# A change to a kernel

A Trainium2 kernel in raw Bass. Each change is traced through the code before it is run; then its result is given, and at the end why.

## The inputs

From the reference program:

~~~python
kernel_name = 'mk_vit_tower_d1_tok_img768_r4_45f281'
~~~

The reference program's inputs, by name, type and shape:

~~~text
x: float32 [32, 3, 64, 64]
L0_tok_W: float32 [192, 768]
L0_tok_b: float32 [192]
L0_attn_W_in: float32 [192, 768]
L0_attn_b_in: float32 [768]
L0_attn_conv_w: float32 [384, 1, 4]
L0_attn_conv_b: float32 [384]
L0_attn_W_x: float32 [384, 32]
L0_attn_b_x: float32 [32]
L0_attn_W_dt: float32 [384, 384]
L0_attn_b_dt: float32 [384]
L0_attn_W_out: float32 [384, 192]
L0_attn_b_out: float32 [192]
L0_ffn_ln1_w: float32 [192]
L0_ffn_ln1_b: float32 [192]
L0_ffn_ln2_w: float32 [192]
L0_ffn_ln2_b: float32 [192]
L0_ffn_attn_qkv_w: float32 [192, 576]
L0_ffn_attn_qkv_b: float32 [576]
L0_ffn_attn_proj_w: float32 [192, 192]
L0_ffn_attn_proj_b: float32 [192]
L0_ffn_w_g: float32 [192, 8]
L0_ffn_exp_fc_w: float32 [8, 192, 768]
L0_ffn_exp_fc_b: float32 [8, 1, 768]
L0_ffn_exp_proj_w: float32 [8, 768, 192]
L0_ffn_exp_proj_b: float32 [8, 1, 192]
~~~

## The kernel

This version passes the check below. Parts that the changes do not touch are left out, as marked.

~~~python
from contextlib import ExitStack
import numpy as np
import concourse.bass as bass
from concourse import mybir
from concourse.alu_op_type import AluOpType as ALU
F32 = mybir.dt.float32
BF16 = mybir.dt.bfloat16
I32 = mybir.dt.int32
ACT = mybir.ActivationFunctionType
AX_X = mybir.AxisListType.X
P = 128
B, T = 32, 16
N = B * T
NT = N // P
BT = P // T
D = 192
HALF = D // 2
PIX = 768
KP = PIX // P
PIECES = 6
INNER = 384
KI = INNER // P
S = 8
SS = S * S
TAPS = 4
HEADS, DH = 12, 16
HH = HEADS // 2
PAIR = 2 * DH
PAIRS = HALF // PAIR
E, TOPK = 8, 2
CAP = 160
CAP += CAP % 2
assert CAP == int(TOPK * 1.25 * N / E)
M2 = CAP // 2
QUAD = 4
REST = CAP - P
assert REST * QUAD == P
HB = 5
F = 768
KF = F // P
J = TOPK * NT
EPS = 1e-5
NEG = -1.0e30
ZERO = 256
WIN = INNER + S
PP_BIN, PP_CW, PP_CB, PP_FCB = 0, KI, KI + KI * TAPS, 2 * KI + KI * TAPS
PP_W = PP_FCB + E * KF
QP_L1W, QP_L1B, QP_L2W, QP_L2B, QP_QB, QP_KB, QP_W = 0, 2, 4, 6, 8, 10, 12
SP_DT, SP_C, SP_Z, SP_W = 0, 1, 2, 3
C_ID, C_TRI, C_ONE = 0, P, 2 * P
C_CM = 3 * P
C_TOKEN = C_CM + T
C_SLOT = C_TOKEN + NT * E * 3
C_BF = C_SLOT + CAP
C_HM = C_BF
C_BM = C_HM + 2
C_CHOICE = C_BM + 2
C_SEL = C_CHOICE + J * E
C_HALF = C_SEL + P
C_HOLE = C_HALF + 2 * NT
C_NHOLE = C_HOLE + E + E // QUAD
C_W = C_NHOLE + E + E // QUAD
PARTS = 3
NOWHERE = 1000.0
OUTPUTS = []
for e in range(E):
    OUTPUTS.append((e, e))
    if e % QUAD == QUAD - 1:
        OUTPUTS.append((e - QUAD + 1, e))
WARM = (6, 24, 4, 8, 6, 20, 4, 12, 6)
def constants():
    c = np.zeros((P, C_W), np.float32)
    p = np.arange(P)
    c[:, C_ID:C_ID + P] = np.eye(P)
    c[:, C_TRI:C_TRI + P] = p[:, None] < p[None, :]
    c[:, C_ONE:C_ONE + P] = 1.0
    c[:HALF, C_CM:C_CM + T] = np.where(np.arange(T)[None, :] <= (p[:HALF] % T)[:, None], 0.0, NEG)
    c[:, C_BM:C_BM + 2] = p[:, None] // T % 2 == np.arange(2)[None, :]
    c[:, C_HM:C_HM + 2] = c[:, C_BM:C_BM + 2] * DH ** -0.5
    token = c[:, C_TOKEN:C_TOKEN + NT * E * 3].reshape(P, NT, E, 3)
    token[..., 0] = p[:, None, None]
    token[..., 1] = 1.0
    token[..., 2] = np.arange(NT)[None, :, None] * P
    c[:, C_TOKEN:C_TOKEN + NT * E * 3] = token.reshape(P, -1)
    c[:, C_SLOT:C_SLOT + CAP] = np.arange(CAP)
    c[:, C_CHOICE:C_CHOICE + J * E] = np.tile(np.arange(E), J)
    hole = J * P + np.arange(len(OUTPUTS))[None, :] * P + p[:, None]
    c[:, C_HOLE:C_HOLE + len(OUTPUTS)] = hole
    c[:, C_NHOLE:C_NHOLE + len(OUTPUTS)] = -hole
    c[:S, C_SEL + SS:C_SEL + 2 * SS] = np.arange(SS)[None, :] // S == np.arange(S)[:, None]
    c[:, C_HALF:C_HALF + 2 * NT] = -0.5
    return c
def vit_block(nc, patches, tok_w, w_in, w_z, w_state, w_out, qkv_w, proj_w, gate_w, fc_w, pj_w,
              pp, qp, sp_par, rows, pj_b, consts, out):
    ctx = ExitStack()
    with ctx:
        def sb(name, shape, dt=F32):
            return ctx.enter_context(nc.sbuf_tensor(name, shape, dt))
        def sem(name):
            return ctx.enter_context(nc.semaphore(name))
        choice_out = nc.dram_tensor("choice_out", (J * P + len(OUTPUTS) * P, D), F32).ap()
        bank = [ctx.enter_context(nc.psum_tensor(f"bank{i}", [P, 512], F32)) for i in range(8)]
        cst = sb("cst", [P, C_W])
        cstb = sb("cstb", [P, C_BF], BF16)
        ppt = sb("ppt", [P, PP_W])
        qpt = sb("qpt", [HALF, QP_W])
        spt = sb("spt", [P, SP_W])
        row = sb("row", [P, 4, D])
        pjb = sb("pjb", [P, E + E // QUAD, D])
        pat = sb("pat", [P, KP, N])
        tokw = sb("tokw", [P, KP, D])
# ... lines 112 to 116 left out
        projw = sb("projw", [HALF, 2, D])
# ... lines 118 to 124 left out
        xp = sb("xp", [P, NT, D])
        x1 = sb("x1", [P, NT, D])
# ... lines 127 to 130 left out
        xT = sb("xT", [HALF, 2, N])
        conv = sb("conv", [P, 2, KI, N])
        xc = sb("xc", [P, KI, N])
# ... lines 134 to 141 left out
        kT = sb("kT", [HALF, 2, N])
        hid = sb("hid", [P, HB, KF, CAP])
        flat_hid = hid[:, :, :, :].rearrange("p b f s -> p (b f s)")
        qx = flat_hid[0:HALF, 0:4 * N].rearrange("p (c b a q) -> p c b a q", c=2, b=B, a=2)
        px = flat_hid[:, 4 * N:4 * N + NT * HEADS * 2 * T].rearrange("p (t h a q) -> p t h a q", t=NT, h=HEADS, a=2)
        v = sb("v", [P, NT, HEADS, DH + 1])
        nmax = sb("nmax", [HALF, 2, B])
        prob = xc[0:HALF, 0:2, :]
        den = sb("den", [P, NT, HEADS])
        o = tokw[:, 0:NT, :]
        oT = kT
        top = sb("top", [P, NT, 8])
        chosen = sb("chosen", [P, NT, 8], mybir.dt.uint32)
        hotb = sb("hotb", [P, J, E], BF16)
# ... lines 156 to 174 left out
        ident = cst[:, C_ID:C_ID + P]
        hmask = cst[0:HALF, C_HM:C_HM + 2]
        bmask = cst[:, C_BM:C_BM + 2]
# ... lines 178 to 182 left out
        in_pjb = sem("in_pjb")
        zeros_ready, zero_rows = sem("zeros_ready"), sem("zero_rows")
        cstb_ready = sem("cstb_ready")
        tok_acc, ln_T, xz_acc, st_acc, ssm_acc, qk_acc, v_acc, s_acc, p_T, o_acc, o_T, x1_acc = (sem(n) for n in (
            "tok_acc", "ln_T", "xz_acc", "st_acc", "ssm_acc", "qk_acc", "v_acc", "s_acc", "p_T", "o_acc", "o_T",
            "x1_acc"))
        lg_acc, pos_acc, xb_acc, fc_acc, pj_acc = (sem(n) for n in ("lg_acc", "pos_acc", "xb_acc", "fc_acc", "pj_acc"))
        ln_ready, xT_act, xT_dve, conv_in, conv_out, xc_ready, small_ready = (sem(n) for n in (
            "ln_ready", "xT_act", "xT_dve", "conv_in", "conv_out", "xc_ready", "small_ready"))
        sz_ready, xrep_ready, decay_ready, g_ready, hb_ready, h_ready = (sem(n) for n in (
            "sz_ready", "xrep_ready", "decay_ready", "g_ready", "hb_ready", "h_ready"))
        qx_act, qx_dve, kT_ready, v_ready, shifted, prob_ready, px_ready, o_ready, oT_act, oT_dve = (
            sem(n) for n in ("qx_act", "qx_dve", "kT_ready", "v_ready", "shifted", "prob_ready", "px_ready",
                             "o_ready", "oT_act", "oT_dve"))
        xpb_ready, h2_ready, base_ready, gap_ready, wgt_ready, hotb_ready, put_ready, oh_ready = (sem(n) for n in (
            "xpb_ready", "h2_ready", "base_ready", "gap_ready", "wgt_ready", "hotb_ready", "put_ready",
            "oh_ready"))
# ... lines 200 to 202 left out
        gathered = [sem(f"gathered{t}") for t in range(NT)]
        dve_step, pool_step = sem("dve_step"), sem("pool_step")
        ln_pool, x1_ready, put_sum = sem("ln_pool"), sem("x1_ready"), sem("put_sum")
        ones_ready, var_ready, rstd_ready = sem("ones_ready"), sem("var_ready"), sem("rstd_ready")
        block = ctx.enter_context(nc.Block())
        @block.sync
        def _(sync):
            for i in range(PIECES):
                k = slice(i * KP // PIECES, (i + 1) * KP // PIECES)
                sync.dma_start(pat[:, k, :], patches[:, k, :]).then_inc(in_tok[i], 16)
            sync.dma_start(win[:], w_in).then_inc(in_ssm, 16)
            sync.dma_start(winz[:], w_z).then_inc(in_ssm, 16)
            sync.dma_start(wst[:], w_state).then_inc(in_ssm, 16)
            sync.dma_start(wout[:], w_out).then_inc(in_ssm, 16)
            sync.dma_start(qkvw[:], qkv_w).then_inc(in_attn, 16)
            sync.dma_start(projw[:], proj_w).then_inc(in_attn, 16)
            sync.dma_start(gatew[:], gate_w).then_inc(in_attn, 16)
            sync.wait_ge(zeros_ready, 1)
            sync.dma_start(choice_out[0:J * P, :].rearrange("(p n) d -> p (n d)", p=P).rearrange(
                "p (r z) -> p r z", z=ZERO), zeros[:].unsqueeze(1).to_broadcast([P, J * D // ZERO, ZERO])).then_inc(
                    zero_rows, 16)
            for e in range(E):
                sync.dma_start(fcw[:, e, :, :], fc_w[:, e, :, :]).then_inc(in_fc[e], 16)
                sync.dma_start(pjw[:, e, :, :], pj_w[:, e, :, :]).then_inc(in_pj[e], 16)
            sync.wait_ge(scattered, 16 * len(OUTPUTS))
            for t in range(NT):
                sync.dma_start(got[:, t:J:NT, :], choice_out[0:J * P, :].rearrange("(j p) d -> p j d", p=P)[
                    :, t:J:NT, :]).then_inc(gathered[t], 16)
            for t in range(NT):
                sync.wait_ge(res_ready, t + 1)
                sync.dma_start(out[t * P:(t + 1) * P, :], h2[:, t, :]).then_inc(stored, 16)
            sync.wait_ge(stored, 16 * NT)
        @block.gpsimd
        def _(pool):
            steps = [0]
            def step(ins):
                steps[0] += 1
                ins.then_inc(pool_step, 1)
                pool.wait_ge(pool_step, steps[0])
            nc.gpsimd.memset(zeros[:], 0.0).then_inc(zeros_ready, 1)
            nc.gpsimd.memset(v[:, :, :, DH:DH + 1], 1.0).then_inc(ones_ready, 1)
            def rstd_of(n, width):
                pool.wait_ge(var_ready, n)
                nc.gpsimd.tensor_tensor(rstd[:, 0:width], ve[:, 0:width], cst[:, C_HALF:C_HALF + width],
                                        ALU.pow).then_inc(rstd_ready, 1)
            def rows_of_last_tile(src, to, factor):
                nc.gpsimd.tensor_scalar(to[:, NT - 1, :], src[:, NT - 1, :], mv[:, NT - 1, 0:1],
                                        rstd[:, factor * NT + NT - 1:factor * NT + NT], ALU.subtract,
                                        ALU.mult).then_inc(ln_pool, 1)
            pool.wait_ge(in_cst, 16)
            rstd_of(1, NT)
            pool.wait_ge(rstd_ready, 1)
            rows_of_last_tile(h, xh, 0)
            pool.wait_ge(in_rows, 16)
            pool.wait_ge(ln_ready, NT - 1)
            pool.wait_ge(ln_pool, 1)
            nc.gpsimd.tensor_tensor(h[:], h[:], row[:, 1:2, :].to_broadcast([P, NT, D]), ALU.add).then_inc(hb_ready, 1)
            rstd_of(2, 2 * NT)
            pool.wait_ge(rstd_ready, 2)
            rows_of_last_tile(h2, xh, 0)
            for t in range(NT):
                ins = nc.gpsimd.tensor_scalar(xp[:, t, :], h2[:, t, :], mv[:, t, 0:1], rstd[:, NT + t:NT + t + 1],
                                              ALU.subtract, ALU.mult)
            step(ins)
            nc.gpsimd.tensor_tensor(xp[:], xp[:], row[:, 3:4, :].to_broadcast([P, NT, D]), ALU.add).then_inc(xpb_ready, 1)
            rstd_of(3, NT)
            pool.wait_ge(rstd_ready, 3)
            rows_of_last_tile(x1, xh, 0)
            pool.wait_ge(part_act, 1)
            nc.gpsimd.tensor_tensor(left, xh[:], parts[:, 0, :, :], ALU.subtract).then_inc(part_pool, 1)
            pool.wait_ge(part_act, 2)
            pool.wait_ge(part_pool, 1)
            nc.gpsimd.tensor_tensor(parts[:, 2, :, :], left, parts[:, 1, :, :], ALU.subtract).then_inc(part_pool, 1)
            nc.gpsimd.tensor_tensor(h2[:], h2[:], x1[:], ALU.add).then_inc(base_ready, 1)
            pool.wait_ge(zero_rows, 16)
            for n in range(len(OUTPUTS)):
                pool.wait_ge(put_ready, n + 1)
                pool.wait_ge(y_ready, n + 1)
                nc.gpsimd.indirect_dma_start(
                    out=choice_out, out_offset=bass.IndirectOffsetOnAxis(ap=put[:, n:n + 1], axis=0),
                    in_=y_rows[:, n, :], in_offset=None).then_inc(scattered, 16)
        @block.scalar
        def _(act):
            for i in range(PIECES):
                k = slice(i * KP // PIECES, (i + 1) * KP // PIECES)
                act.dma_start(tokw[:, k, :], tok_w[:, k, :]).then_inc(in_tok[i], 16)
            act.dma_start(cst[:], consts).then_inc(in_cst, 16)
            act.dma_start(ppt[:], pp).then_inc(in_small, 16)
            act.dma_start(qpt[:], qp).then_inc(in_small, 16)
            act.dma_start(spt[:], sp_par).then_inc(in_small, 16)
            act.dma_start(row[:], rows.partition_broadcast(P)).then_inc(in_rows, 16)
            act.dma_start(pjb[:, 0:E, :], pj_b.partition_broadcast(P)).then_inc(in_pjb, 16)
            for e in range(E):
# ... lines 296 to 300 left out
            act.wait_ge(ln_T, 1)
            nc.scalar.activation(xT[:, 0, :], bank[4][0:HALF, :], ACT.Copy).then_inc(xT_act, 1)
            act.wait_ge(bcw_ready, 1)
            for m in range(KI):
                act.wait_ge(xz_acc, m + 1)
                nc.scalar.activation(conv[:, 0, m, :], bank[(6 + m) % 8][:], ACT.Identity,
                                     bias=ppt[:, PP_BIN + m:PP_BIN + m + 1]).then_inc(conv_in, 1)
                own = PP_CW + m * TAPS + TAPS - 1
                nc.scalar.activation(conv[:, 1, m, :], bank[(6 + m) % 8][:], ACT.Identity, scale=ppt[:, own:own + 1],
                                     bias=bcw[:, m:m + 1]).then_inc(conv_in, 1)
            act.wait_ge(xz_acc, KI + 1)
            nc.scalar.activation(sz[:], bank[1][0:SS, :], ACT.Silu, bias=spt[0:SS, SP_Z:SP_Z + 1]).then_inc(sz_ready, 1)
            for m in range(KI):
                act.wait_ge(conv_out, m + 1)
                nc.scalar.activation(xc[:, m, :], conv[:, 1, m, :], ACT.Silu,
                                     bias=ppt[:, PP_CB + m:PP_CB + m + 1]).then_inc(xc_ready, 1)
            act.wait_ge(st_acc, 1)
            nc.scalar.activation(xrep[SS:2 * SS, :], bank[4][SS:2 * SS, :], ACT.Copy).then_inc(xrep_ready, 1)
            act.wait_ge(st_acc, 2)
            act.wait_ge(small_ready, 2)
            nc.scalar.activation(decay[:], bank[2][0:SS, :], ACT.Sigmoid, scale=-1.0, bias=ndtb[:]).then_inc(decay_ready, 1)
            act.wait_ge(ln_T, 3)
            nc.scalar.activation(xT[:, 0, :], bank[1][0:HALF, :], ACT.Identity, scale=qpt[:, QP_L1W:QP_L1W + 1],
                                 bias=qpt[:, QP_L1B:QP_L1B + 1]).then_inc(xT_act, 1)
            act.wait_ge(qk_acc, 1)
            act.wait_ge(small_ready, 2)
            for a in range(2):
                nc.scalar.activation(qx[:, 0, :, a, :], bank[3][0:HALF, :].rearrange("p (b q) -> p b q", b=B),
                                     ACT.Identity, scale=hmask[:, a:a + 1], bias=qbm[:, a:a + 1]).then_inc(qx_act, 1)
            for c in range(2):
                act.wait_ge(qk_acc, c + 3)
                nc.scalar.activation(kT[:, c, :], bank[5 + c][0:HALF, :], ACT.Identity,
                                     bias=qpt[:, QP_KB + c:QP_KB + c + 1]).then_inc(kT_ready, 1)
            for c in range(2):
                act.wait_ge(shifted, c + 1)
                nc.scalar.activation(prob[:, c, :], prob[:, c, :], ACT.Exp).then_inc(prob_ready, 1)
            act.wait_ge(o_T, 1)
            nc.scalar.activation(oT[:, 0, :], bank[3][0:HALF, :], ACT.Copy).then_inc(oT_act, 1)
            act.wait_ge(ln_T, 5)
            nc.scalar.activation(xT[:, 0, :], bank[1][0:HALF, :], ACT.Identity, scale=qpt[:, QP_L2W:QP_L2W + 1],
                                 bias=qpt[:, QP_L2B:QP_L2B + 1]).then_inc(xT_act, 1)
            act.wait_ge(ln_ready, 3 * (NT - 1))
            act.wait_ge(ln_pool, 3)
            nc.scalar.activation(parts[:, 0, :, :], xh[:], ACT.Copy).then_inc(part_act, 1)
            act.wait_ge(part_pool, 1)
            nc.scalar.activation(parts[:, 1, :, :], left, ACT.Copy).then_inc(part_act, 1)
            act.wait_ge(gap_ready, 1)
            for k in range(TOPK):
                nc.scalar.activation(wgt[:, k * NT:(k + 1) * NT], gap[:], ACT.Sigmoid,
                                     scale=(1.0, -1.0)[k]).then_inc(wgt_ready, 1)
            for e in range(E):
                for m in range(2):
# ... lines 353 to 357 left out
                    for n in range(KF // 2):
                        f = m * KF // 2 + n
                        nc.scalar.activation(
                            hid[:, e % HB, f, :], bank[2 * (e % 2) + m][:, n * CAP:(n + 1) * CAP], ACT.Gelu,
                            bias=ppt[:, PP_FCB + e * KF + f:PP_FCB + e * KF + f + 1]).then_inc(hid_ready, 1)
        @block.tensor
        def _(pe):
            mm = nc.tensor.matmul
            def keep_warm(to, n):
                for _ in range(n):
                    mm(to[:], zeros_b[:, 0:P], zeros_b[:], start=True, stop=True)
            def transpose_halves(to, src, signal, ready):
                for c in range(2):
                    for t in range(NT):
                        if c == 0:
                            ready(t)
                        ins = nc.tensor.transpose(to[c][0:HALF, t * P:(t + 1) * P], src[:, t, c * HALF:(c + 1) * HALF],
                                                  ident)
                    ins.then_inc(signal, 1)
            def normalised(n):
                def ready(t):
                    if t < NT - 1:
                        pe.wait_ge(ln_ready, n * (NT - 1) + t + 1)
                    else:
                        pe.wait_ge(ln_pool, n + 1)
                return ready
# ... lines 384 to 411 left out
            pe.wait_ge(xc_ready, 1)
            mm(bank[4][:], cst[0:S, C_SEL:C_SEL + P], xc[0:S, 0, :], start=True, stop=True).then_inc(st_acc, 1)
            for k in range(KI):
                pe.wait_ge(xc_ready, k + 1)
                ins = mm(bank[2][:], wst[:, k, 0:2 * SS], xc[:, k, :], start=(k == 0), stop=(k == KI - 1))
            ins.then_inc(st_acc, 1)
            for k in range(KI):
                ins = mm(bank[3][0:SS, :], wst[:, k, 2 * SS:3 * SS], xc[:, k, :], start=(k == 0), stop=(k == KI - 1))
            ins.then_inc(st_acc, 1)
            keep_warm(bank[0], WARM[4])
            pe.wait_ge(g_ready, 1)
            for t in range(NT):
                mm(bank[(5 + t) % 8][:, 0:D], cz[:, t * P:(t + 1) * P], wout[:], start=True, stop=True).then_inc(ssm_acc, 1)
            keep_warm(bank[3], WARM[5])
            transpose_halves((bank[1], bank[2]), xh, ln_T, normalised(1))
# ... lines 427 to 430 left out
            for kind in range(2):
                for c in range(2):
                    at = kind * D + c * HALF
                    for k in range(2):
                        ins = mm(bank[3 + 2 * kind + c][0:HALF, :], qkvw[:, k, at:at + HALF], xT[:, k, :],
                                 start=(k == 0), stop=(k == 1))
                    ins.then_inc(qk_acc, 1)
            for t in range(NT):
                for k in range(2):
                    ins = mm(bank[(7, 0)[t // 2]][:, (t % 2) * D:(t % 2 + 1) * D], xT[:, k, t * P:(t + 1) * P],
                             qkvw[:, k, 2 * D:3 * D], start=(k == 0), stop=(k == 1))
                ins.then_inc(v_acc, 1)
            pe.wait_ge(cstb_ready, 1)
            for c in range(2):
                mm(bank[1 + c][0:HALF, :], cstb[0:HALF, C_ID:C_ID + HALF],
                   cstb[0:HALF, C_CM:C_CM + T].unsqueeze(1).to_broadcast([HALF, B, T]), start=True, stop=False,
                   skip_group_check=True)
                pe.wait_ge((qx_act, qx_dve)[c], 2)
                pe.wait_ge(kT_ready, c + 1)
                for b in range(B):
                    for i in range(PAIRS):
                        r = slice(i * PAIR, (i + 1) * PAIR)
                        ins = mm(bank[1 + c][r, b * T:(b + 1) * T], qx[r, c, b, :, :].rearrange("p h q -> p (h q)"),
                                 kT[r, c, b * T:(b + 1) * T], start=False, stop=(b == B - 1), skip_group_check=True,
                                 tile_position=(i * PAIR, i * PAIR))
                ins.then_inc(s_acc, 1)
            for c in range(2):
                pe.wait_ge(prob_ready, c + 1)
                for t in range(NT):
                    ins = nc.tensor.transpose(bank[3 + t][:, c * HALF:(c + 1) * HALF], prob[:, c, t * P:(t + 1) * P],
                                              ident[0:HALF, 0:HALF])
                    if c == 1:
                        ins.then_inc(p_T, 1)
            pe.wait_ge(ones_ready, 1)
            pe.wait_ge(v_ready, NT)
            for t in range(NT):
                pe.wait_ge(px_ready, t + 1)
                for hd in range(HEADS):
                    for i in range(P // PAIR):
                        r = slice(i * PAIR, (i + 1) * PAIR)
                        ins = mm(bank[(7 + t) % 8][r, hd * (DH + 1):(hd + 1) * (DH + 1)],
                                 px[r, t, hd, :, :].rearrange("p b q -> p (b q)"), v[r, t, hd, :], start=True, stop=True,
                                 tile_position=(i * PAIR, i * PAIR))
                ins.then_inc(o_acc, 1)
            transpose_halves((bank[3], bank[4]), o, o_T, lambda t: pe.wait_ge(o_ready, t + 1))
            pe.wait_ge(oT_act, 1)
            pe.wait_ge(oT_dve, 1)
            for t in range(NT):
                for k in range(2):
                    ins = mm(bank[(5 + t) % 8][:, 0:D], oT[:, k, t * P:(t + 1) * P], projw[:, k, :],
                             start=(k == 0), stop=(k == 1))
                ins.then_inc(x1_acc, 1)
            keep_warm(bank[3], WARM[7])
            transpose_halves((bank[1], bank[2]), xh, ln_T, normalised(2))
            pe.wait_ge(xT_act, 3)
            pe.wait_ge(xT_dve, 3)
# ... lines 487 to 525 left out
            def hidden(e):
                pe.wait_ge(xbT_ready, 2 * (e + 1))
                pe.wait_ge(in_fc[e], 16)
                if e >= 2:
                    pe.wait_ge(hid_ready, KF * (e - 1))
                for f in range(KF):
                    to = bank[2 * (e % 2) + f // (KF // 2)][:, f % (KF // 2) * CAP:(f % (KF // 2) + 1) * CAP]
                    for c in range(2):
                        ins = mm(to, fcw[:, e, c, f * P:(f + 1) * P], xbT[:, e % 2, c, :], start=(c == 0), stop=(c == 1))
                    if f % (KF // 2) == KF // 2 - 1:
                        ins.then_inc(fc_acc, 1)
# ... lines 537 to 567 left out
        def _(dve):
            V = nc.vector
            steps, sums = [0], [0]
            def step(ins):
                steps[0] += 1
                ins.then_inc(dve_step, 1)
                dve.wait_ge(dve_step, steps[0])
            norms = [0]
            def layer_norm(src, to, both=False, added=None):
                for t in range(NT):
                    if added:
                        added(t)
                    ins = V.bn_stats(st[:, t, :], src[:, t, :])
                step(ins)
                for t in range(NT):
                    ins = V.bn_aggr(mv[:, t, :], st[:, t, :])
                step(ins)
                if both:
                    V.tensor_scalar(ve[:, 0:NT], mv[:, :, 1], 1.0 + EPS, EPS * EPS, ALU.mult, ALU.add)
                    V.tensor_scalar(ve[:, NT:2 * NT], mv[:, :, 1], EPS, None, ALU.add).then_inc(var_ready, 1)
                else:
                    V.tensor_scalar(ve[:, 0:NT], mv[:, :, 1], EPS, None, ALU.add).then_inc(var_ready, 1)
                norms[0] += 1
                dve.wait_ge(rstd_ready, norms[0])
                for t in range(NT - 1):
                    V.tensor_scalar(to[:, t, :], src[:, t, :], mv[:, t, 0:1], rstd[:, t:t + 1],
                                    ALU.subtract, ALU.mult).then_inc(ln_ready, 1)
            dve.wait_ge(in_rows, 16)
            def add_b(t):
                dve.wait_ge(tok_acc, t + 1)
                V.tensor_tensor(h[:, t, :], bank[t][:, 0:D], row[:, 0, :], ALU.add).then_inc(h_ready, 1)
                dve.wait_ge(h_ready, t + 1)
# ... lines 600 to 619 left out
            dve.wait_ge(xrep_ready, 1)
            dve.wait_ge(st_acc, 2)
            V.scalar_tensor_tensor(bx[:], bank[2][SS:2 * SS, :], spt[SS:2 * SS, SP_DT:SP_DT + 1], xrep[SS:2 * SS, :],
                                   ALU.add, ALU.mult)
            dve.wait_ge(decay_ready, 1)
            step(V.memset(decay[:].rearrange("p (b t) -> p b t", b=B)[:, :, 0:1], 0.0))
            step(V.tensor_tensor_scan(hs, decay[:], bx[:], 0.0, ALU.mult, ALU.add))
            dve.wait_ge(st_acc, 3)
            dve.wait_ge(sz_ready, 1)
            step(V.scalar_tensor_tensor(cz[:], bank[3][0:SS, :], spt[0:SS, SP_C:SP_C + 1], sz[:], ALU.add, ALU.mult))
            V.tensor_tensor(cz[:], hs, cz[:], ALU.mult).then_inc(g_ready, 1)
            dve.wait_ge(hb_ready, 1)
            def add_ssm(t):
                dve.wait_ge(ssm_acc, t + 1)
                V.tensor_tensor(h2[:, t, :], bank[(5 + t) % 8][:, 0:D], h[:, t, :], ALU.add).then_inc(h2_ready, 1)
                dve.wait_ge(h2_ready, t + 1)
            layer_norm(h2, xh, both=True, added=add_ssm)
            dve.wait_ge(ln_T, 4)
            V.tensor_scalar(xT[:, 1, :], bank[2][0:HALF, :], qpt[:, QP_L1W + 1:QP_L1W + 2], qpt[:, QP_L1B + 1:QP_L1B + 2],
                            ALU.mult, ALU.add).then_inc(xT_dve, 1)
            dve.wait_ge(qk_acc, 2)
            for a in range(2):
                V.tensor_scalar(qx[:, 1, :, a, :], bank[4][0:HALF, :].rearrange("p (b q) -> p b q", b=B),
                                qpt[:, QP_QB + 1:QP_QB + 2], hmask[:, a:a + 1], ALU.add, ALU.mult).then_inc(qx_dve, 1)
            for t in range(NT):
                dve.wait_ge(v_acc, 2 * (t // 2) + 2)
                V.tensor_tensor(v[:, t, :, 0:DH], bank[(7, 0)[t // 2]][:, (t % 2) * D:(t % 2 + 1) * D].rearrange(
                    "p (h d) -> p h d", h=HEADS), row[:, 2, :].rearrange("p (h d) -> p h d", h=HEADS),
                    ALU.add).then_inc(v_ready, 1)
            for c in range(2):
                dve.wait_ge(s_acc, c + 1)
                scores = bank[1 + c][0:HALF, :].rearrange("p (b k) -> p b k", b=B)
                step(V.tensor_reduce(nmax[:, c, :], scores, AX_X, ALU.max))
                V.tensor_tensor(prob[:, c, :].rearrange("p (b k) -> p b k", b=B), scores,
                                nmax[:, c, :].unsqueeze(2).to_broadcast([HALF, B, T]), ALU.subtract).then_inc(shifted, 1)
            for t in range(NT):
                dve.wait_ge(p_T, t + 1)
                V.tensor_tensor(px[:, t, :, :, :],
                                bank[3 + t][:, 0:D].rearrange("p (h q) -> p h q", h=HEADS).unsqueeze(2).to_broadcast(
                                    [P, HEADS, 2, T]),
                                bmask.unsqueeze(1).unsqueeze(3).to_broadcast([P, HEADS, 2, T]),
                                ALU.mult).then_inc(px_ready, 1)
            for t in range(NT):
                dve.wait_ge(o_acc, t + 1)
                ot = bank[(7 + t) % 8][:, 0:HEADS * (DH + 1)].rearrange("p (h d) -> p h d", h=HEADS)
                step(V.reciprocal(den[:, t, :], ot[:, :, DH]))
                V.tensor_tensor(o[:, t, :].rearrange("p (h d) -> p h d", h=HEADS), ot[:, :, 0:DH],
                                den[:, t, :].unsqueeze(2).to_broadcast([P, HEADS, DH]), ALU.mult).then_inc(o_ready, 1)
            dve.wait_ge(o_T, 2)
            V.tensor_copy(oT[:, 1, :], bank[4][0:HALF, :]).then_inc(oT_dve, 1)
            dve.wait_ge(xpb_ready, 1)
            def add_attention(t):
                dve.wait_ge(x1_acc, t + 1)
                V.tensor_tensor(x1[:, t, :], bank[(5 + t) % 8][:, 0:D], xp[:, t, :], ALU.add).then_inc(x1_ready, 1)
                dve.wait_ge(x1_ready, t + 1)
            layer_norm(x1, xh, added=add_attention)
            dve.wait_ge(ln_T, 6)
            V.tensor_scalar(xT[:, 1, :], bank[2][0:HALF, :], qpt[:, QP_L2W + 1:QP_L2W + 2], qpt[:, QP_L2B + 1:QP_L2B + 2],
                            ALU.mult, ALU.add).then_inc(xT_dve, 1)
            dve.wait_ge(lg_acc, 1)
            for t in range(NT):
# ... lines 681 to 689 left out
            ins.then_inc(hotb_ready, 1)
            V.tensor_tensor(gap[:], top[:, :, 0], top[:, :, 1], ALU.subtract).then_inc(gap_ready, 1)
            dve.wait_ge(hotb_ready, 1)
            V.scalar_tensor_tensor(token[:, :, :, 2], hotb[:, NT:J, :], float(N), token[:, :, :, 2],
                                   ALU.mult, ALU.add).then_inc(token_ready, 1)
            step(V.tensor_tensor(miss[:], hotb[:, 0:NT, :], hotb[:, NT:J, :], ALU.add))
            step(V.tensor_scalar(miss[:], miss[:], -NOWHERE, NOWHERE, ALU.mult, ALU.add))
# ... lines 697 to 700 left out
            def one_hot(e):
                if e >= 2:
                    dve.wait_ge(xb_acc, e - 1)
                for t in range(NT):
                    V.tensor_scalar(oh[:, e % 2, t, :], cstb[:, C_SLOT:C_SLOT + CAP], place[:, t, e:e + 1], None,
                                    ALU.is_equal).then_inc(oh_ready, 1)
            def affine(e):
                dve.wait_ge(xb_acc, e + 1)
                if e >= 2:
                    dve.wait_ge(fc_acc, 2 * (e - 1))
                for c in range(2):
                    V.tensor_scalar(xbT[:, e % 2, c, :], bank[5 + e % 2][0:HALF, c * CAP:(c + 1) * CAP],
                                    qpt[:, QP_L2W + c:QP_L2W + c + 1], qpt[:, QP_L2B + c:QP_L2B + c + 1],
                                    ALU.mult, ALU.add).then_inc(xbT_ready, 1)
# ... lines 715 to 728 left out
            def outputs(n):
                dve.wait_ge(pj_acc, n + 1)
                first_e, last_e = OUTPUTS[n]
                own = first_e if first_e == last_e else E + first_e // QUAD
                V.tensor_tensor(y_rows[:, n, :], bank[(4, 7)[n % 2]][:, 0:D], pjb[:, own, :], ALU.add).then_inc(y_ready, 1)
# ... lines 734 to 757 left out
def kernel(x, L0_tok_W, L0_tok_b, L0_attn_W_in, L0_attn_b_in, L0_attn_conv_w, L0_attn_conv_b, L0_attn_W_x,
# ... lines 759 to 764 left out
    def a(v):
        return np.asarray(v)
    def halves(w):
        return a(w).reshape(2, HALF, -1).transpose(1, 0, 2)
    def chunks(w):
        w = a(w)
        return w.reshape(w.shape[0] // P, P, -1).transpose(1, 0, 2)
    def by_j(w):
        return np.tile(w, S)
    def by_i(w):
        return np.repeat(w, S, axis=-1)
# ... lines 776 to 778 left out
    w_x, qkv_b = a(L0_attn_W_x), a(L0_ffn_attn_qkv_b)
# ... lines 780 to 782 left out
        a(L0_attn_conv_b).reshape(KI, P).T,
        a(L0_ffn_exp_fc_b).reshape(E, KF, P).transpose(2, 0, 1).reshape(P, E * KF)], axis=1)
    qp = np.concatenate([a(v).reshape(2, HALF).T for v in (
        L0_ffn_ln1_w, L0_ffn_ln1_b, L0_ffn_ln2_w, L0_ffn_ln2_b, qkv_b[:D], qkv_b[D:2 * D])], axis=1)
    state_b = np.stack([
        np.concatenate([by_j(b_dt[:S]), by_j(b_x[2 * S:3 * S])]),
        np.concatenate([by_j(b_x[3 * S:4 * S])] * 2),
        np.concatenate([by_i(b_in[INNER:WIN])] * 2)], axis=1)
    data = {
# ... lines 792 to 803 left out
        "pp": pp,
        "qp": qp,
        "sp_par": state_b,
        "rows": np.stack([a(L0_tok_b), a(L0_attn_b_out), qkv_b[2 * D:], a(L0_ffn_attn_proj_b)]),
        "pj_b": a(L0_ffn_exp_proj_b).reshape(E, D),
        "consts": constants(),
    }
    nc = bacc.Bacc("TRN2", target_bir_lowering=False, num_devices=1)
    arrays, args = {}, []
    for name, v in data.items():
        v = np.ascontiguousarray(v)
        arrays[f"in_{name}"] = v
        args.append(nc.dram_tensor(f"in_{name}", v.shape, mybir.dt.from_np(v.dtype), kind="ExternalInput").ap())
    args.append(nc.dram_tensor("out_0_dram", (N, D), F32, kind="ExternalOutput").ap())
# ... lines 818 to 821 left out
~~~

## The check

Each version is built for the chip and then run in the instruction-level simulator with its race detector on. The run must end, and the outputs must be finite and agree with the reference within bounds. A version can fail by a data race, a semaphore race, a deadlock, NaN or inf, wrong values, a read of memory that it has not written, or a refusal by the build. The simulator fills memory that was never written with NaN and refuses most reads of bytes that still belong to an earlier tile.

## Change 1, to the kernel above

~~~diff
--- before.py
+++ after.py
@@ -27,6 +27,10 @@
 HH = HEADS // 2
 PAIR = 2 * DH
 PAIRS = HALF // PAIR
+U = 2
+UB, UN = B // U, N // U
+UT = NT // U
+IP = P // PAIR
 E, TOPK = 8, 2
 CAP = 160
 CAP += CAP % 2
@@ -67,7 +71,10 @@
     OUTPUTS.append((e, e))
     if e % QUAD == QUAD - 1:
         OUTPUTS.append((e - QUAD + 1, e))
-WARM = (6, 24, 4, 8, 6, 20, 4, 12, 6)
+WARM = (6, 24, 4, 8, 6, 20, 4, 12, 6, 3, 4, 4, 4, 2, 4)
+O_BANK = ((7, 0, 3, 4), (1, 2, 5, 6))
+PT_BANK = (5, 6, 6, 5)
+X1_BANK = (7, 0, 3, 4)
 def constants():
     c = np.zeros((P, C_W), np.float32)
     p = np.arange(P)
@@ -144,12 +151,13 @@
         flat_hid = hid[:, :, :, :].rearrange("p b f s -> p (b f s)")
         qx = flat_hid[0:HALF, 0:4 * N].rearrange("p (c b a q) -> p c b a q", c=2, b=B, a=2)
         px = flat_hid[:, 4 * N:4 * N + NT * HEADS * 2 * T].rearrange("p (t h a q) -> p t h a q", t=NT, h=HEADS, a=2)
-        v = sb("v", [P, NT, HEADS, DH + 1])
-        nmax = sb("nmax", [HALF, 2, B])
-        prob = xc[0:HALF, 0:2, :]
-        den = sb("den", [P, NT, HEADS])
-        o = tokw[:, 0:NT, :]
-        oT = kT
+        v = sb("v", [P, NT, D])
+        top_score = sb("top_score", [HALF, 2 * UB])
+        total = sb("total", [HALF, U, 2 * UB])
+        prob = xc[0:HALF, 0:U, :]
+        o_half = tokw[0:HALF, :, :].rearrange("p k d -> p (k d)")[:, 0:2 * N].rearrange(
+            "p (u i n) -> p u i n", u=U, i=IP)
+        oT = xT[:, :, :].rearrange("p c n -> p (c n)").rearrange("p (k i n) -> p k i n", k=2 * NT, i=IP)
         top = sb("top", [P, NT, 8])
         chosen = sb("chosen", [P, NT, 8], mybir.dt.uint32)
         hotb = sb("hotb", [P, J, E], BF16)
@@ -183,17 +191,16 @@
         in_pjb = sem("in_pjb")
         zeros_ready, zero_rows = sem("zeros_ready"), sem("zero_rows")
         cstb_ready = sem("cstb_ready")
-        tok_acc, ln_T, xz_acc, st_acc, ssm_acc, qk_acc, v_acc, s_acc, p_T, o_acc, o_T, x1_acc = (sem(n) for n in (
-            "tok_acc", "ln_T", "xz_acc", "st_acc", "ssm_acc", "qk_acc", "v_acc", "s_acc", "p_T", "o_acc", "o_T",
-            "x1_acc"))
+        tok_acc, ln_T, xz_acc, st_acc, ssm_acc, qk_acc, v_acc, s_acc, p_T, o_acc, x1_acc = (sem(n) for n in (
+            "tok_acc", "ln_T", "xz_acc", "st_acc", "ssm_acc", "qk_acc", "v_acc", "s_acc", "p_T", "o_acc", "x1_acc"))
         lg_acc, pos_acc, xb_acc, fc_acc, pj_acc = (sem(n) for n in ("lg_acc", "pos_acc", "xb_acc", "fc_acc", "pj_acc"))
         ln_ready, xT_act, xT_dve, conv_in, conv_out, xc_ready, small_ready = (sem(n) for n in (
             "ln_ready", "xT_act", "xT_dve", "conv_in", "conv_out", "xc_ready", "small_ready"))
         sz_ready, xrep_ready, decay_ready, g_ready, hb_ready, h_ready = (sem(n) for n in (
             "sz_ready", "xrep_ready", "decay_ready", "g_ready", "hb_ready", "h_ready"))
-        qx_act, qx_dve, kT_ready, v_ready, shifted, prob_ready, px_ready, o_ready, oT_act, oT_dve = (
-            sem(n) for n in ("qx_act", "qx_dve", "kT_ready", "v_ready", "shifted", "prob_ready", "px_ready",
-                             "o_ready", "oT_act", "oT_dve"))
+        qx_act, qx_dve, kT_act, kT_dve, v_ready, shifted, exp_ready, prob_ready, px_act, px_dve, o_ready, oT_ready = (
+            sem(n) for n in ("qx_act", "qx_dve", "kT_act", "kT_dve", "v_ready", "shifted", "exp_ready", "prob_ready",
+                             "px_act", "px_dve", "o_ready", "oT_ready"))
         xpb_ready, h2_ready, base_ready, gap_ready, wgt_ready, hotb_ready, put_ready, oh_ready = (sem(n) for n in (
             "xpb_ready", "h2_ready", "base_ready", "gap_ready", "wgt_ready", "hotb_ready", "put_ready",
             "oh_ready"))
@@ -203,7 +210,9 @@
         gathered = [sem(f"gathered{t}") for t in range(NT)]
         dve_step, pool_step = sem("dve_step"), sem("pool_step")
         ln_pool, x1_ready, put_sum = sem("ln_pool"), sem("x1_ready"), sem("put_sum")
-        ones_ready, var_ready, rstd_ready = sem("ones_ready"), sem("var_ready"), sem("rstd_ready")
+        var_ready, rstd_ready = sem("var_ready"), sem("rstd_ready")
+        def pT(t):
+            return bank[PT_BANK[t]][:, 0:D].rearrange("p (h q) -> p h q", h=HEADS)
         block = ctx.enter_context(nc.Block())
         @block.sync
         def _(sync):
@@ -240,7 +249,6 @@
                 ins.then_inc(pool_step, 1)
                 pool.wait_ge(pool_step, steps[0])
             nc.gpsimd.memset(zeros[:], 0.0).then_inc(zeros_ready, 1)
-            nc.gpsimd.memset(v[:, :, :, DH:DH + 1], 1.0).then_inc(ones_ready, 1)
             def rstd_of(n, width):
                 pool.wait_ge(var_ready, n)
                 nc.gpsimd.tensor_tensor(rstd[:, 0:width], ve[:, 0:width], cst[:, C_HALF:C_HALF + width],
@@ -327,15 +335,28 @@
             for a in range(2):
                 nc.scalar.activation(qx[:, 0, :, a, :], bank[3][0:HALF, :].rearrange("p (b q) -> p b q", b=B),
                                      ACT.Identity, scale=hmask[:, a:a + 1], bias=qbm[:, a:a + 1]).then_inc(qx_act, 1)
-            for c in range(2):
-                act.wait_ge(qk_acc, c + 3)
-                nc.scalar.activation(kT[:, c, :], bank[5 + c][0:HALF, :], ACT.Identity,
-                                     bias=qpt[:, QP_KB + c:QP_KB + c + 1]).then_inc(kT_ready, 1)
-            for c in range(2):
-                act.wait_ge(shifted, c + 1)
-                nc.scalar.activation(prob[:, c, :], prob[:, c, :], ACT.Exp).then_inc(prob_ready, 1)
-            act.wait_ge(o_T, 1)
-            nc.scalar.activation(oT[:, 0, :], bank[3][0:HALF, :], ACT.Copy).then_inc(oT_act, 1)
+            act.wait_ge(qk_acc, 3)
+            nc.scalar.activation(kT[:, 0, :], bank[5][0:HALF, :], ACT.Identity,
+                                 bias=qpt[:, QP_KB:QP_KB + 1]).then_inc(kT_act, 1)
+            def spread_probabilities(t):
+                act.wait_ge(p_T, t + 1)
+                for a in range(2):
+                    nc.scalar.activation(px[:, t, :, a, :], pT(t), ACT.Copy, scale=bmask[:, a:a + 1]).then_inc(
+                        px_act, 1)
+            def outputs_of_even_heads(u):
+                act.wait_ge(o_acc, u + 1)
+                for i in range(IP):
+                    nc.scalar.activation(o_half[:, u, i, :], bank[O_BANK[u][i]][0:HALF, 0:P], ACT.Copy,
+                                         scale=bmask[0:HALF, 0:1]).then_inc(o_ready, 1)
+            act.wait_ge(shifted, 1)
+            nc.scalar.activation(prob[:, 0, :], prob[:, 0, :], ACT.Exp).then_inc(exp_ready, 1)
+            for t in range(NT // U):
+                spread_probabilities(t)
+            act.wait_ge(shifted, 2)
+            nc.scalar.activation(prob[:, 1, :], prob[:, 1, :], ACT.Exp).then_inc(exp_ready, 1)
+            outputs_of_even_heads(0)
+            spread_probabilities(NT - 1)
+            outputs_of_even_heads(1)
             act.wait_ge(ln_T, 5)
             nc.scalar.activation(xT[:, 0, :], bank[1][0:HALF, :], ACT.Identity, scale=qpt[:, QP_L2W:QP_L2W + 1],
                                  bias=qpt[:, QP_L2B:QP_L2B + 1]).then_inc(xT_act, 1)
@@ -435,52 +456,80 @@
                         ins = mm(bank[3 + 2 * kind + c][0:HALF, :], qkvw[:, k, at:at + HALF], xT[:, k, :],
                                  start=(k == 0), stop=(k == 1))
                     ins.then_inc(qk_acc, 1)
-            for t in range(NT):
+            def values(t):
                 for k in range(2):
                     ins = mm(bank[(7, 0)[t // 2]][:, (t % 2) * D:(t % 2 + 1) * D], xT[:, k, t * P:(t + 1) * P],
                              qkvw[:, k, 2 * D:3 * D], start=(k == 0), stop=(k == 1))
                 ins.then_inc(v_acc, 1)
             pe.wait_ge(cstb_ready, 1)
-            for c in range(2):
-                mm(bank[1 + c][0:HALF, :], cstb[0:HALF, C_ID:C_ID + HALF],
+            for u in range(U):
+                mm(bank[1 + u][0:HALF, :], cstb[0:HALF, C_ID:C_ID + HALF],
                    cstb[0:HALF, C_CM:C_CM + T].unsqueeze(1).to_broadcast([HALF, B, T]), start=True, stop=False,
                    skip_group_check=True)
-                pe.wait_ge((qx_act, qx_dve)[c], 2)
-                pe.wait_ge(kT_ready, c + 1)
-                for b in range(B):
-                    for i in range(PAIRS):
-                        r = slice(i * PAIR, (i + 1) * PAIR)
-                        ins = mm(bank[1 + c][r, b * T:(b + 1) * T], qx[r, c, b, :, :].rearrange("p h q -> p (h q)"),
-                                 kT[r, c, b * T:(b + 1) * T], start=False, stop=(b == B - 1), skip_group_check=True,
-                                 tile_position=(i * PAIR, i * PAIR))
-                ins.then_inc(s_acc, 1)
-            for c in range(2):
-                pe.wait_ge(prob_ready, c + 1)
-                for t in range(NT):
-                    ins = nc.tensor.transpose(bank[3 + t][:, c * HALF:(c + 1) * HALF], prob[:, c, t * P:(t + 1) * P],
-                                              ident[0:HALF, 0:HALF])
-                    if c == 1:
-                        ins.then_inc(p_T, 1)
-            pe.wait_ge(ones_ready, 1)
-            pe.wait_ge(v_ready, NT)
-            for t in range(NT):
-                pe.wait_ge(px_ready, t + 1)
-                for hd in range(HEADS):
-                    for i in range(P // PAIR):
-                        r = slice(i * PAIR, (i + 1) * PAIR)
-                        ins = mm(bank[(7 + t) % 8][r, hd * (DH + 1):(hd + 1) * (DH + 1)],
-                                 px[r, t, hd, :, :].rearrange("p b q -> p (b q)"), v[r, t, hd, :], start=True, stop=True,
-                                 tile_position=(i * PAIR, i * PAIR))
+            values(0)
+            for u in range(U):
+                for c in range(2):
+                    if u == 0:
+                        pe.wait_ge((qx_act, qx_dve)[c], 2)
+                        pe.wait_ge((kT_act, kT_dve)[c], 1)
+                    for n in range(UB):
+                        b = u * UB + n
+                        at = c * UN + n * T
+                        for i in range(PAIRS):
+                            r = slice(i * PAIR, (i + 1) * PAIR)
+                            ins = mm(bank[1 + u][r, at:at + T], qx[r, c, b, :, :].rearrange("p h q -> p (h q)"),
+                                     kT[r, c, b * T:(b + 1) * T], start=False, stop=(c == 1 and n == UB - 1),
+                                     skip_group_check=True, tile_position=(i * PAIR, i * PAIR))
+                        if n == UB - 1 and c == 1:
+                            ins.then_inc(s_acc, 1)
+                        if n == UB // 2 and 2 * u + c < NT - 1:
+                            values(2 * u + c + 1)
+                        if 2 * u + c == NT - 1 and n in (4, 12):
+                            keep_warm(bank[3], WARM[9])
+            def transpose_probabilities(u):
+                pe.wait_ge(prob_ready, u + 1)
+                for t in range(u * UT, (u + 1) * UT):
+                    for c in range(2):
+                        at = c * UN + t % UT * P
+                        ins = nc.tensor.transpose(bank[PT_BANK[t]][:, c * HALF:(c + 1) * HALF], prob[:, u, at:at + P],
+                                                  ident[0:HALF, 0:HALF])
+                    ins.then_inc(p_T, 1)
+            def attend(u):
+                for t in range(u * UT, (u + 1) * UT):
+                    if t == NT - 2:
+                        pe.wait_ge(px_dve, 1)
+                    else:
+                        pe.wait_ge(px_act, 2 * min(t + 1, NT - 1))
+                for t in range(u * UT, (u + 1) * UT):
+                    for pair in range(HEADS // 2):
+                        c, g = pair // PAIRS, pair % PAIRS
+                        for i in range(IP):
+                            r = slice(i * PAIR, (i + 1) * PAIR)
+                            ins = mm(bank[O_BANK[u][i]][g * PAIR:(g + 1) * PAIR, 0:2 * P].rearrange(
+                                         "p (h k n) -> p h k n", h=2, k=2 * UT)[:, :, t % UT * 2 + c, :],
+                                     v[r, t, pair * PAIR:(pair + 1) * PAIR],
+                                     px[r, t, 2 * pair:2 * pair + 2, :, :].rearrange("p h a q -> p h (a q)"),
+                                     start=True, stop=True, tile_position=(i * PAIR, g * PAIR))
                 ins.then_inc(o_acc, 1)
-            transpose_halves((bank[3], bank[4]), o, o_T, lambda t: pe.wait_ge(o_ready, t + 1))
-            pe.wait_ge(oT_act, 1)
-            pe.wait_ge(oT_dve, 1)
-            for t in range(NT):
-                for k in range(2):
-                    ins = mm(bank[(5 + t) % 8][:, 0:D], oT[:, k, t * P:(t + 1) * P], projw[:, k, :],
-                             start=(k == 0), stop=(k == 1))
-                ins.then_inc(x1_acc, 1)
-            keep_warm(bank[3], WARM[7])
+            def project_attention(u):
+                pe.wait_ge(oT_ready, IP * (u + 1))
+                for t in range(u * UT, (u + 1) * UT):
+                    for k in range(2):
+                        ins = mm(bank[X1_BANK[t]][:, 0:D], oT[:, 2 * t + k, :, :].rearrange("p i n -> p (i n)"), projw[:, k, :],
+                                 start=(k == 0), stop=(k == 1))
+                    ins.then_inc(x1_acc, 1)
+            keep_warm(bank[3], WARM[10])
+            transpose_probabilities(0)
+            pe.wait_ge(v_ready, 2)
+            keep_warm(bank[3], WARM[11])
+            attend(0)
+            keep_warm(bank[6], WARM[12])
+            transpose_probabilities(1)
+            project_attention(0)
+            pe.wait_ge(px_act, 2 * (NT - 1))
+            attend(1)
+            project_attention(1)
+            keep_warm(bank[5], WARM[7])
             transpose_halves((bank[1], bank[2]), xh, ln_T, normalised(2))
             pe.wait_ge(xT_act, 3)
             pe.wait_ge(xT_dve, 3)
@@ -641,36 +690,49 @@
             for a in range(2):
                 V.tensor_scalar(qx[:, 1, :, a, :], bank[4][0:HALF, :].rearrange("p (b q) -> p b q", b=B),
                                 qpt[:, QP_QB + 1:QP_QB + 2], hmask[:, a:a + 1], ALU.add, ALU.mult).then_inc(qx_dve, 1)
-            for t in range(NT):
-                dve.wait_ge(v_acc, 2 * (t // 2) + 2)
-                V.tensor_tensor(v[:, t, :, 0:DH], bank[(7, 0)[t // 2]][:, (t % 2) * D:(t % 2 + 1) * D].rearrange(
-                    "p (h d) -> p h d", h=HEADS), row[:, 2, :].rearrange("p (h d) -> p h d", h=HEADS),
-                    ALU.add).then_inc(v_ready, 1)
-            for c in range(2):
-                dve.wait_ge(s_acc, c + 1)
-                scores = bank[1 + c][0:HALF, :].rearrange("p (b k) -> p b k", b=B)
-                step(V.tensor_reduce(nmax[:, c, :], scores, AX_X, ALU.max))
-                V.tensor_tensor(prob[:, c, :].rearrange("p (b k) -> p b k", b=B), scores,
-                                nmax[:, c, :].unsqueeze(2).to_broadcast([HALF, B, T]), ALU.subtract).then_inc(shifted, 1)
-            for t in range(NT):
-                dve.wait_ge(p_T, t + 1)
-                V.tensor_tensor(px[:, t, :, :, :],
-                                bank[3 + t][:, 0:D].rearrange("p (h q) -> p h q", h=HEADS).unsqueeze(2).to_broadcast(
-                                    [P, HEADS, 2, T]),
-                                bmask.unsqueeze(1).unsqueeze(3).to_broadcast([P, HEADS, 2, T]),
-                                ALU.mult).then_inc(px_ready, 1)
-            for t in range(NT):
-                dve.wait_ge(o_acc, t + 1)
-                ot = bank[(7 + t) % 8][:, 0:HEADS * (DH + 1)].rearrange("p (h d) -> p h d", h=HEADS)
-                step(V.reciprocal(den[:, t, :], ot[:, :, DH]))
-                V.tensor_tensor(o[:, t, :].rearrange("p (h d) -> p h d", h=HEADS), ot[:, :, 0:DH],
-                                den[:, t, :].unsqueeze(2).to_broadcast([P, HEADS, DH]), ALU.mult).then_inc(o_ready, 1)
-            dve.wait_ge(o_T, 2)
-            V.tensor_copy(oT[:, 1, :], bank[4][0:HALF, :]).then_inc(oT_dve, 1)
+            dve.wait_ge(qk_acc, 4)
+            V.tensor_scalar(kT[:, 1, :], bank[6][0:HALF, :], qpt[:, QP_KB + 1:QP_KB + 2], None, ALU.add).then_inc(kT_dve, 1)
+            def copy_values(g):
+                dve.wait_ge(v_acc, 2 * g + 2)
+                V.tensor_tensor(v[:, 2 * g:2 * g + 2, :], bank[(7, 0)[g]][:, 0:2 * D].rearrange(
+                    "p (t d) -> p t d", t=2), row[:, 2:3, :].to_broadcast([P, 2, D]), ALU.add).then_inc(v_ready, 1)
+            def shift(u):
+                dve.wait_ge(s_acc, u + 1)
+                scores = bank[1 + u][0:HALF, :].rearrange("p (b k) -> p b k", k=T)
+                step(V.tensor_reduce(top_score[:], scores, AX_X, ALU.max))
+                V.tensor_tensor(prob[:, u, :].rearrange("p (b k) -> p b k", k=T), scores,
+                                top_score[:].unsqueeze(2).to_broadcast([HALF, 2 * UB, T]), ALU.subtract).then_inc(
+                                    shifted, 1)
+            def normalise(u):
+                dve.wait_ge(exp_ready, u + 1)
+                weights = prob[:, u, :].rearrange("p (b k) -> p b k", k=T)
+                step(V.tensor_reduce(total[:, u, :], weights, AX_X, ALU.add))
+                step(V.reciprocal(total[:, u, :], total[:, u, :]))
+                V.tensor_tensor(weights, weights, total[:, u, :].unsqueeze(2).to_broadcast([HALF, 2 * UB, T]),
+                                ALU.mult).then_inc(prob_ready, 1)
+            def outputs_of_odd_heads(u):
+                for i in range(IP):
+                    dve.wait_ge(o_ready, IP * u + i + 1)
+                    V.scalar_tensor_tensor(oT[:, u * 2 * UT:(u + 1) * 2 * UT, i, :],
+                                           bank[O_BANK[u][i]][0:HALF, P:2 * P].rearrange("p (k n) -> p k n", k=2 * UT),
+                                           bmask[0:HALF, 1:2],
+                                           o_half[:, u, i, :].rearrange("p (k n) -> p k n", k=2 * UT), ALU.mult, ALU.add).then_inc(oT_ready, 1)
+            copy_values(0)
+            shift(0)
+            normalise(0)
+            copy_values(1)
+            shift(1)
+            normalise(1)
+            outputs_of_odd_heads(0)
+            dve.wait_ge(p_T, NT - 1)
+            V.tensor_tensor(px[:, NT - 2, :, :, :],
+                            pT(NT - 2).unsqueeze(2).to_broadcast([P, HEADS, 2, T]),
+                            bmask.unsqueeze(1).unsqueeze(3).to_broadcast([P, HEADS, 2, T]), ALU.mult).then_inc(px_dve, 1)
+            outputs_of_odd_heads(1)
             dve.wait_ge(xpb_ready, 1)
             def add_attention(t):
                 dve.wait_ge(x1_acc, t + 1)
-                V.tensor_tensor(x1[:, t, :], bank[(5 + t) % 8][:, 0:D], xp[:, t, :], ALU.add).then_inc(x1_ready, 1)
+                V.tensor_tensor(x1[:, t, :], bank[X1_BANK[t]][:, 0:D], xp[:, t, :], ALU.add).then_inc(x1_ready, 1)
                 dve.wait_ge(x1_ready, t + 1)
             layer_norm(x1, xh, added=add_attention)
             dve.wait_ge(ln_T, 6)
~~~

### Trace

1. Hunks in order.
- Constants: U=2, UB=16, UN=256, UT=2, IP=4.
- WARM grows to 15 entries; O_BANK, PT_BANK=(5,6,6,5), X1_BANK=(7,0,3,4).
- Buffers: `v` loses its ones column; `top_score`, `total` new; `o_half` aliases `tokw`; `oT` now aliases `xT`.
- Semaphores: `o_T`, `kT_ready`, `px_ready`, `oT_act`, `oT_dve`, `ones_ready` go; `kT_act`, `kT_dve`, `exp_ready`, `px_act`, `px_dve`, `oT_ready` come; `pT(t)` added.
- GpSimd: the ones memset goes.
- ScalarE: kT half 0, Exp, px for t=0,1,3, even-head outputs.
- TensorE: scores by batch half u in banks 1+u, `values` interleaved, transposed attention outputs, projection into X1_BANK, new `keep_warm` calls on banks 3 and 6, and the `WARM[7]` call moved from bank 3 to bank 5.
- VectorE: kT half 1, `copy_values`, `shift`, `normalise`, px for t=2, odd-head outputs, `add_attention` from X1_BANK.

2. Shapes. `prob` is [96,2,512]; a score bank holds 32 groups of 16, matching `top_score` [96,32]. `o_half` needs 1024 of the 6·192=1152 columns of `tokw`. `oT` is 1024 columns as k=8, i=4, n=32. In `attend` the output view is h=2, k=4, n=32, a [32,2,32] block, and the moving `px` operand is [32,2,32]. All agree.

3. Operand legality. Both Copy activations take a pointer scale (`bmask[:, a:a + 1]`, `bmask[0:HALF, 0:1]`). The Trainium skill page "ScalarE activation tables: per-element evaluation and per-set limits" says scale may be a per-partition pointer for any table, and also that Copy's id gets special operand handling whose content it does not give; the doubt stays small and open. `scalar_tensor_tensor` has one PSUM input, and its SBUF input and pointer both start at partition 0. Tile positions (i·32, g·32) equal the start partitions of `v[r]` and the output.

4. Arithmetic. Scores: rows are (head in pair, q), since `hmask` selects 16 of 32 contraction rows per a. Column `c*UN + n*T` is batch u·16+n, half c. The transpose of `prob[:, u, c*256 + t%2*128 : +128]` gives 128 tokens of tile t by 96 (head, q) columns. `attend` gives rows (head', d) and columns (h, a, q); rows with head'=0 are kept from h=0 (columns 0:128, `bmask[.,0]`), rows with head'=1 from h=1 (columns 128:256, `bmask[.,1]`). `oT[:, 2t+k]` then holds 128 tokens by feature half k. The result matches the old computation.

5. TensorE order: mask, values 0, scores u0 (values 1, 2), scores u1 (values 3, warm bank 3), warm 3, TP0, warm 3, attend0, warm 6, TP1, PA0, attend1, PA1, warm 5. Are the counts reachable? `v_acc` reaches 2 in u0 c0 and 4 in u1 c0. `px_act`: 2, 4 after t=0,1; 6 after t=3; `attend(1)` waits 2·min(4,3)=6 and `px_dve` 1. `o_ready` and `oT_ready` reach 4 then 8. PA0 waits `oT_ready` 4, which needs `outputs_of_odd_heads(0)` after `normalise(1)` and `o_ready` 4 after attend0; none needs anything behind PA0. `p_T` 3 and 4 come from TP1, before attend1. No cycle forms.

6. Early banks. Warm bank 3 follows the waits `qx_act` 2 and `kT_act` 1, so ScalarE's q read is done. TP0 writes banks 5 and 6, last read for kT: closed by `pe.wait_ge((kT_act, kT_dve)[c], 1)`. The mask write to bank 2 now precedes the `qx_dve` wait; the VectorE read of bank 2 increments `xT_dve`, and the wait before the qkv matmuls lies in lines 427 to 430, which are left out. Bank 4's reader is covered by `qx_dve` 2.

7. `attend(0)` writes banks 7, 0, 3, 4. Banks 7 and 0 are read by `copy_values(0)` and `(1)`: `pe.wait_ge(v_ready, 2)` covers both. Each row tile i has its own bank, so row tiles do not share one.

8. Is `keep_warm(bank[6], WARM[12])` safe against `spread_probabilities(1)` reading bank 6? `attend(0)` waited `px_act` 4 before it. TP1 writes bank 6 (t=2) and bank 5 (t=3) after the same wait. VectorE reads bank 6 for t=2 after `p_T` 3, while the t=3 transposes go to bank 5: different banks.

9. PA0 overwrites banks 7 and 0. ScalarE read their columns 0:128 (`o_ready` 1, 2) and VectorE 128:256; `oT_ready` 4 implies all four of each, because each VectorE op waited `o_ready` i+1. That same wait keeps the two readers off one bank at once: VectorE on bank i runs after ScalarE finished bank i. PA1 writes banks 3 and 4 after `oT_ready` 8.

10. `attend(1)` writes banks 1, 2, 5, 6. Bank 1 was read by `shift(0)` and bank 2 by `shift(1)`; `shifted` 2 precedes Exp, `exp_ready` 2, `normalise(1)` and `prob_ready` 2, waited in TP1. Bank 5 waits `px_act` 6, bank 6 waits `px_dve` 1. After PA1, warm bank 5 and the later transposes into banks 1 and 2 follow `oT_ready` 8. `add_attention` reads bank 7 at `x1_acc` 1 and bank 0 at 2, which attend1 leaves alone.

11. `oT` aliasing `xT`. The last TensorE reads of `xT` are `values(3)`. VectorE's first `oT` write follows `dve.wait_ge(v_acc, 4)` in `copy_values(1)`. The writers are disjoint: u=0 fills k 0:4, u=1 fills k 4:8, while PA0 reads only k 0..3. The later `xT` rewrites wait `ln_T` 5 and 6, incremented by transposes issued after PA1; the Trainium skill page "TensorE: Matmul & The Clock Gate" states that matmuls end in program order, and PA1 also feeds `x1_acc`, which the layer norm behind those transposes needs. `o_half` overwrites `tokw`, whose readers finished long before `o_acc`.

12. Same-engine neighbours. `top_score` is now one buffer for both halves. `shift(0)`'s subtract reads it without a `step`, and `shift(1)`'s reduce rewrites it. Between them `dve.wait_ge(exp_ready, 1)` depends on Exp, which waited `shifted` 1, so the read has completed. `normalise` steps after the reduce and the reciprocal; its in-place multiply follows `exp_ready`. On ScalarE, `o_half` u=0 and u=1 are disjoint, and the px writes for a=0,1 are disjoint strided slices.

13. Semaphore sources. Every new semaphore has a single incrementing engine; `px_act` and `px_dve` are split for that reason. Removed waits: `ones_ready` goes with its memset, and `v_ready` NT becomes 2 to match two increments. All of `v` and `px` is written before `attend` reads it. PSUM reads of columns 0:256 on partitions 0:96 are all written by the six pairs × two t.

14. Accumulation bits. The mask matmul with start clears and sets banks 1 and 2 over 96 partitions; interleaved `values` and warm calls start only in banks 7, 0, 3. The `attend` matmuls each start and stop, so cleared bits leave earlier data intact.

15. Weighing. No certain fault appears. The riskiest new access is attend1 overwriting banks 2, 5 and 6, closed by `pe.wait_ge(prob_ready, u + 1)`, `px_act` 6 and `px_dve` 1. Residual doubt lies in the pointer scale on Copy and the strided matmul output. The version is expected to pass.

Verdict before the run: it passes the check (chance of passing: 77 in 100).

### Result

The version passed the check.

## Why change 1 passed

A near version failed with a data race:

~~~text
PsumBankConflict: PSUM bank conflict (core 0): PE WRITE(bank7) and the earlier PE WRITE(bank7) both use PSUM bank 7, partitions 0-31, and nothing orders them: the earlier instruction is PE instruction #360 and engine PE is only synchronized with PE instructions through #355. PSUM collision: two Tensor Engine matmuls from different row tiles (stationary operands at SBUF partitions 0 and 32, tiling mode 32x32) write the same PSUM bank quadrant (partitions 0-31 and 0-31) without ordering. The PE array runs different row tiles of one tiling mode concurrently; on trn2 this is NRT error 1004 (PSUM_COLLISION) at 4 or more fp32 columns per matmul and silently wrong sums at 1-2 columns.
[cut]
~~~

From that version to this one (the hunks that bear on the fault; 14 others are left out):

~~~diff
--- before.py
+++ after.py
@@ -71,5 +73,7 @@
         OUTPUTS.append((e - QUAD + 1, e))
 WARM = (6, 24, 4, 8, 6, 20, 4, 12, 6, 3, 4, 4, 4, 2, 4)
-O_BANK = ((7, 0), (1, 2))
+O_BANK = ((7, 0, 3, 4), (1, 2, 5, 6))
+PT_BANK = (5, 6, 6, 5)
+X1_BANK = (7, 0, 3, 4)
 def constants():
     c = np.zeros((P, C_W), np.float32)
@@ -484,34 +489,32 @@
             def transpose_probabilities(u):
                 pe.wait_ge(prob_ready, u + 1)
-                for t in range(u * NT // U, (u + 1) * NT // U):
+                for t in range(u * UT, (u + 1) * UT):
                     for c in range(2):
-                        at = c * UN + (t % (NT // U)) * P
-                        ins = nc.tensor.transpose(bank[3 + t][:, c * HALF:(c + 1) * HALF], prob[:, u, at:at + P],
+                        at = c * UN + t % UT * P
+                        ins = nc.tensor.transpose(bank[PT_BANK[t]][:, c * HALF:(c + 1) * HALF], prob[:, u, at:at + P],
                                                   ident[0:HALF, 0:HALF])
                     ins.then_inc(p_T, 1)
             def attend(u):
-                for t in range(u * NT // U, (u + 1) * NT // U):
+                for t in range(u * UT, (u + 1) * UT):
                     if t == NT - 2:
                         pe.wait_ge(px_dve, 1)
                     else:
                         pe.wait_ge(px_act, 2 * min(t + 1, NT - 1))
-                for c in range(2):
-                    to = bank[O_BANK[u][c]][0:HALF, :].rearrange("p (h n) -> p h n", h=2)
-                    for t in range(u * NT // U, (u + 1) * NT // U):
-                        for i in range(P // PAIR):
+                for t in range(u * UT, (u + 1) * UT):
+                    for pair in range(HEADS // 2):
+                        c, g = pair // PAIRS, pair % PAIRS
+                        for i in range(IP):
                             r = slice(i * PAIR, (i + 1) * PAIR)
-                            at = t % (NT // U) * P + i * PAIR
-                            for g in range(PAIRS):
-                                pair = c * PAIRS + g
-                                ins = mm(to[g * PAIR:(g + 1) * PAIR, :, at:at + PAIR],
-                                         v[r, t, pair * PAIR:(pair + 1) * PAIR],
-                                         px[r, t, 2 * pair:2 * pair + 2, :, :].rearrange("p h a q -> p h (a q)"),
-                                         start=True, stop=True, tile_position=(i * PAIR, g * PAIR))
-                    ins.then_inc(o_acc, 1)
+                            ins = mm(bank[O_BANK[u][i]][g * PAIR:(g + 1) * PAIR, 0:2 * P].rearrange(
+                                         "p (h k n) -> p h k n", h=2, k=2 * UT)[:, :, t % UT * 2 + c, :],
+                                     v[r, t, pair * PAIR:(pair + 1) * PAIR],
+                                     px[r, t, 2 * pair:2 * pair + 2, :, :].rearrange("p h a q -> p h (a q)"),
+                                     start=True, stop=True, tile_position=(i * PAIR, g * PAIR))
+                ins.then_inc(o_acc, 1)
             def project_attention(u):
-                pe.wait_ge(oT_ready, 2 * (u + 1))
-                for t in range(u * NT // U, (u + 1) * NT // U):
+                pe.wait_ge(oT_ready, IP * (u + 1))
+                for t in range(u * UT, (u + 1) * UT):
                     for k in range(2):
-                        ins = mm(bank[3 + t][:, 0:D], oT[:, k, t * P:(t + 1) * P], projw[:, k, :],
+                        ins = mm(bank[X1_BANK[t]][:, 0:D], oT[:, 2 * t + k, :, :].rearrange("p i n -> p (i n)"), projw[:, k, :],
                                  start=(k == 0), stop=(k == 1))
                     ins.then_inc(x1_acc, 1)
~~~

The exposed place is `attend`. The old output matmuls wrote `bank[(7 + t) % 8][r, ...]` with `tile_position=(i * PAIR, i * PAIR)`, so each row tile had its own quadrant. The change sets `tile_position=(i * PAIR, g * PAIR)`: the quadrant follows `g`, so all four row tiles `i` write partitions `g * PAIR:(g + 1) * PAIR`.

What keeps it right is `bank[O_BANK[u][i]]` with `O_BANK = ((7, 0, 3, 4), (1, 2, 5, 6))`: one bank per row tile. The near version chose `to = bank[O_BANK[u][c]]`. For u=0, c=0, g=0, row tiles i=0 and i=1 (`v[r, ...]` at partitions 0 and 32) both wrote bank 7, partitions 0-31, 64 columns each, with no wait between them. That is likely the pair in the message, which gives the same bank and partitions.

The rule comes from the message and from the Trainium skill page "PSUM — Partial Sum Buffer": two row tiles of one tiling mode writing one bank and quadrant without ordering collide, even at disjoint columns. That page also quotes a vendor rule for the whole bank, wider than the message. The score matmuls put three row tiles into `bank[1 + u]` on separate quadrants, as before the change; on a chip that is not run.

The trace in hindsight. The forecast was right. Step 7 decided it: "Each row tile i has its own bank". Step 15 ranked the `attend(1)` overwrites as riskiest; the near version's failure points to step 7's check instead.

Step 6 misleads in "now precedes the `qx_dve` wait", which suggests a change: the old loop also issued the bank 2 mask before `pe.wait_ge((qx_act, qx_dve)[c], 2)`. Step 6's order for bank 2, as it says itself, and step 11's claim on the readers of `tokw` rested on left-out lines. No step tested the score matmuls for row tiles sharing `bank[1 + u]`.

The pass shows that the build and the simulator accept the pointer scale on Copy and the strided matmul output; the chip is not run.

To carry over. When a change gives tiled matmuls a `tile_position` whose column no longer follows its row, list the bank and quadrant written by each row tile. Unordered row tiles of one tiling mode must not share a bank and quadrant, even at disjoint columns.
